# A change to a kernel

A Trainium2 kernel in raw Bass. Each change is traced through the code before it is run; then its result is given, and at the end why.

## The inputs

From the reference program:

~~~python
kernel_name = 'mk_seq_preln_d4_jaxref_r8_4867f0'
~~~

The reference program's inputs, by name, type and shape:

~~~text
L0_attn_x: float32 [32, 256, 128]
L0_attn_Wq: float32 [4, 128, 128]
L0_attn_bq: float32 [4, 128]
L0_attn_Wk: float32 [4, 128, 128]
L0_attn_bk: float32 [4, 128]
L0_attn_Wv: float32 [4, 128, 128]
L0_attn_bv: float32 [4, 128]
L0_attn_Wo: float32 [4, 128, 128]
L0_attn_bo: float32 [4, 128]
L0_attn_ln1_s: float32 [4, 128]
L0_attn_ln1_b: float32 [4, 128]
L0_attn_W1: float32 [4, 128, 512]
L0_attn_b1: float32 [4, 512]
L0_attn_W2: float32 [4, 512, 128]
L0_attn_b2: float32 [4, 128]
L0_attn_ln2_s: float32 [4, 128]
L0_attn_ln2_b: float32 [4, 128]
L0_ffn_weight: float32 [128, 128]
L0_ffn_bias: float32 [128]
L0_ffn_lora_A: float32 [8, 8, 128]
L0_ffn_lora_B: float32 [8, 128, 8]
L0_ffn_gate_w: float32 [8, 128]
L0_ffn_gate_b: float32 [8]
L1_attn_W_DQ: float32 [64, 8]
L1_attn_W_UQ: float32 [8, 64]
L1_attn_W_DKV: float32 [128, 8]
L1_attn_W_UKV: float32 [16, 128]
L1_attn_W_QR: float32 [64, 8]
L1_attn_W_KR: float32 [64, 8]
L1_attn_W_O: float32 [8, 8]
L1_attn_q_norm_w: float32 [8]
L1_attn_k_norm_w: float32 [8]
L1_ffn_gate_weight: float32 [8, 128]
L1_ffn_W1: float32 [8, 128, 512]
L1_ffn_b1: float32 [8, 512]
L1_ffn_W2: float32 [8, 512, 128]
L1_ffn_b2: float32 [8, 128]
L1_ffn_Ws1: float32 [128, 512]
L1_ffn_bs1: float32 [512]
L1_ffn_Ws2: float32 [512, 128]
L1_ffn_bs2: float32 [128]
L2_attn_Wq: float32 [128, 128]
L2_attn_Wk: float32 [128, 128]
L2_attn_Wv: float32 [128, 128]
L2_attn_Wb: float32 [128, 16]
L2_attn_Wo: float32 [128, 128]
L2_attn_ln1: float32 [128]
L2_attn_ln2: float32 [128]
L2_attn_Wg: float32 [128, 512]
L2_attn_Wu: float32 [128, 512]
L2_attn_Wd: float32 [512, 128]
L2_ffn_W_r: float32 [128, 128]
L2_ffn_W_k: float32 [128, 128]
L2_ffn_W_v: float32 [128, 128]
L2_ffn_mu_r: float32 [128]
L2_ffn_mu_k: float32 [128]
L3_attn_W_DQ: float32 [128, 32]
L3_attn_b_DQ: float32 [32]
L3_attn_W_UQ: float32 [32, 1024]
L3_attn_b_UQ: float32 [1024]
L3_attn_W_DKV: float32 [128, 32]
L3_attn_b_DKV: float32 [32]
L3_attn_W_UK: float32 [32, 1024]
L3_attn_b_UK: float32 [1024]
L3_attn_W_UV: float32 [32, 1024]
L3_attn_b_UV: float32 [1024]
L3_attn_W_QR: float32 [32, 256]
L3_attn_b_QR: float32 [256]
L3_attn_W_KR: float32 [128, 32]
L3_attn_b_KR: float32 [32]
L3_attn_W_O: float32 [1024, 128]
L3_attn_b_O: float32 [128]
L3_ffn_gate_w: float32 [16, 128]
L3_ffn_gate_bias: float32 [16]
L3_ffn_w1: float32 [16, 64, 128]
L3_ffn_w2: float32 [16, 128, 64]
L3_ffn_w3: float32 [16, 64, 128]
L3_ffn_ws1: float32 [64, 128]
L3_ffn_ws2: float32 [128, 64]
L3_ffn_ws3: float32 [64, 128]
~~~

## The kernel

This version passes the check below. Parts that the changes do not touch are left out, as marked.

~~~python
from contextlib import ExitStack
import concourse.bass as bass
from concourse import mybir
FP32 = mybir.dt.float32
I32 = mybir.dt.int32
ACT = mybir.ActivationFunctionType
ALU = mybir.AluOpType
AX = mybir.AxisListType
P = 128
B, S = 32, 256
TOK = B * S
C = 512
SEQ = C // S
# ... lines 14 to 18 left out
class Stage:
# ... lines 20 to 28 left out
    def sbuf(self, name, shape, dtype=FP32):
        return self.stack.enter_context(self.nc.sbuf_tensor(f"{self.name}_{name}", shape, dtype))
    def psum(self, name, shape, dtype=FP32):
        return self.stack.enter_context(self.nc.psum_tensor(f"{self.name}_{name}", shape, dtype))
# ... lines 33 to 44 left out
    def wait(self, n=None):
# ... lines 46 to 54 left out
def make_constants(nc, k):
    with Stage(nc, "const") as st:
        zeroed, ident_done = st.sem("zeroed"), st.sem("ident_done")
        with nc.Block() as block:
            @block.gpsimd
            def _(pool):
# ... lines 61 to 63 left out
                nc.gpsimd.memset(k.ident[:, :], 0.0).then_inc(zeroed, 1)
                pool.wait_ge(zeroed, 2)
                nc.gpsimd.affine_select(out=k.ident[:, :], in_=k.ident[:, :], compare_op=ALU.not_equal,
# ... lines 67 to 87 left out
        mm = nc.tensor.matmul(var_ps[:, t:t + 1], square[:, t * P:(t + 1) * P], k.mean[:, 0:1],
                              start=True, stop=True)
    mm.then_inc(ns.var_ready, 1)
def norm_pe_spread(nc, pe, k, ns, at, rstd, spread_ps):
    pe.wait_ge(ns.rstd_ready, at)
    for t in range(TPC):
        mm = nc.tensor.transpose(spread_ps[:, t * P:(t + 1) * P], rstd[:, t:t + 1].to_broadcast([P, P]),
                                 k.ident[:, :])
# ... lines 96 to 116 left out
    for _ in range(3):
# ... lines 118 to 120 left out
def l0_attention(nc, k, w_dram, x):
    NB, FF, HT = 4, 512, 4
    LN_PER_TRIP = 1 + 2 * NB
    with Stage(nc, "l0a") as st:
        ncol = w_dram.shape[1]
# ... lines 126 to 137 left out
        two = range(STREAMS)
# ... lines 139 to 154 left out
        bank = [[st.psum(f"ps{s}{j}", [P, C]) for j in range(4)] for s in two]
# ... lines 156 to 318 left out
def bcast(ap, axis, n):
    a = ap.unsqueeze(axis)
    shape = list(a.shape)
    shape[axis] = n
    return a.to_broadcast(shape)
# ... lines 324 to 334 left out
def l0_ffn(nc, k, w_dram, x):
    E, R, TOPK, SCALING = 8, 8, 2, 2.0
    ER = E * R
    with Stage(nc, "l0f") as st:
        w = st.sbuf("w", [P, w_dram.shape[1]])
        o = 0
        cuts = []
# ... lines 342 to 346 left out
        two = range(STREAMS)
# ... lines 348 to 356 left out
        gx = [st.sbuf(f"gx{s}", [P, TPC, E, R]) for s in two]
# ... lines 358 to 362 left out
        bank = [[st.psum(f"ps{s}{j}", [P, C]) for j in range(4)] for s in two]
# ... lines 364 to 376 left out
        with nc.Block() as block:
# ... lines 378 to 381 left out
            def _(pe):
                pe.wait_ge(loaded, 16)
                with pe.Fori(0, TRIPS) as trip:
# ... lines 385 to 401 left out
                    for s in two:
                        pe.wait_ge(gates_ready, t2 + s + 1)
                        for t in range(TPC):
                            mm = nc.tensor.matmul(bank[s][0][0:ER, t * P:(t + 1) * P],
                                                  gx[s][:, t, :, :].rearrange("p e r -> p (e r)"),
                                                  k.ident[:, :], start=True, stop=True)
# ... lines 408 to 412 left out
            def _(act):
                with act.Fori(0, TRIPS) as trip:
# ... lines 415 to 417 left out
                    for s in two:
                        act.wait_ge(xa_ready, t2 + s + 1)
                        nc.scalar.activation(xa[s][:, :], bank[s][2][0:ER, :], ACT.Copy).then_inc(xa_copied, 1)
# ... lines 421 to 424 left out
            def _(dve):
                dve.sem_inc(done, 1)
                dve.wait_ge(loaded, 16)
                with dve.Fori(0, TRIPS) as trip:
# ... lines 429 to 436 left out
                    for s in two:
                        dve.wait_ge(logits_ready, t2 + s + 1)
                        ps = bank[s][1][:, 0:TPC * E].rearrange("p (t e) -> p t e", e=E)
                        ch.wait(ch.mark(nc.vector.tensor_tensor(lg[s][:, :, :], ps, bcast(gate_b, 1, TPC), ALU.add)))
# ... lines 441 to 446 left out
                    for s in two:
# ... lines 448 to 454 left out
                        nc.vector.tensor_copy(gx[s][:, :, :, :], bcast(gates[s][:, :, :], 3, R)).then_inc(gates_ready, 1)
# ... lines 456 to 470 left out
def l1_attention(nc, k, w_dram, x):
    H, HD, EPS = 16, 8, 1.1920929e-07
    G, J, W = 8, 2, 64
# ... lines 474 to 476 left out
    RING = 6
# ... lines 478 to 484 left out
    with Stage(nc, "l1a") as st:
        w = st.sbuf("w", [P, w_dram.shape[1]])
        cuts, o = {}, 0
        for name, rows, width in (("dq", 64, P), ("uq", 64, P), ("dkv", P, P), ("uk", P, P), ("kr", 64, P),
                                  ("qr", 64, P), ("uv", HD, P), ("o", HD, P), ("qw", P, 1), ("kw", P, 1)):
# ... lines 490 to 497 left out
        selmax = st.sbuf("selmax", [P, G, J, W], BF16)
# ... lines 499 to 501 left out
        identb = st.sbuf("identb", [P, P], BF16)
# ... lines 503 to 518 left out
        negT = st.sbuf("negT", [3 * H, S], BF16)
        probs = [st.sbuf(f"probs{b}", [P, UNITS, C]) for b in range(SEQ)]
        rsum = st.sbuf("rsum", [P, C])
        bank = [st.psum(f"ps{j}", [P, C]) for j in range(8)]
        loaded, const_step, const_ready = st.sem("loaded"), st.sem("const_step"), st.sem("const_ready")
# ... lines 524 to 552 left out
        ROUNDS_Q = [(1, g, 2, S) for g in range(0, G, 2)] + [(0, g, 4, P) for g in range(0, G, 4)]
        ROUNDS_K = [(0, g, 2, S) for g in range(0, G, 2)] + [(1, g, 4, P) for g in range(0, G, 4)]
        heads_v = vm[:, :, :, :].rearrange("p t f (i w) -> p t f i w", w=STEP)
        with nc.Block() as block:
# ... lines 557 to 560 left out
            def _(pool):
                pool.sem_inc(ticked, 1)
                for m, v in ((block8, 1.0), (mean8, 1.0 / HD), (one_row, 0.0), (vm, 0.0), (selmax, 0.0),
                             (mask, 0.0), *((m, 0.0) for m in selk + selq)):
                    full = m[tuple(slice(None) for _ in m.shape)]
                    nc.gpsimd.memset(full, v).then_inc(const_step, 1)
                nc.gpsimd.tensor_copy(identb[:, :], k.ident[:, :]).then_inc(const_step, 1)
# ... lines 568 to 576 left out
                for sel, parts in ((selk, PART_K), (selq, PART_Q)):
                    for c, part in enumerate(parts):
                        if part is not None:
                            select(sel[part][:, :, :, c * HD:(c + 1) * HD], [[-J * HD, G], [-HD, J], [-1, HD]],
                                   1, 0, ALU.not_equal, 1.0)
                select(selmax[:, :, :, MAX_ROW:MAX_ROW + 3], [[-J, G], [-1, J], [-H, 3]], 1, 0, ALU.not_equal, 1.0)
# ... lines 583 to 587 left out
                nc.gpsimd.memset(tick[:, :], 0.0).then_inc(const_ready, 1)
# ... lines 589 to 605 left out
            def _(act):
                def front(c):
                    norm_act_square(nc, act, ns, c + 1, cen[:, :], sq[:, :])
                    for j, (copy, square) in enumerate(((qc, sqq), (kc, sqk))):
                        act.wait_ge(qkr_ready, c * 3 + j + 1)
                        nc.scalar.activation(square[:, :], bank[j][:, :], ACT.Square)
                        nc.scalar.activation(copy[:, :], bank[j][:, :], ACT.Copy).then_inc(qk_copied, 1)
                    for i, (part, rest) in enumerate(((kparts[0], ke), (qparts[0], qc), (kparts[1], ke), (qparts[1], qc))):
                        act.wait_ge(rest_ready, c * 6 + i + 1)
                        nc.scalar.activation(part[:, :], rest[:, :], ACT.Copy).then_inc(part_ready, 1)
                def spreads(c):
                    act.wait_ge(v_ready, c + 1)
                    v = bank[5][:, :].rearrange("p (t h d) -> p t h d", t=TPC, h=H)
                    nc.scalar.activation(heads_v[:, :, 0, :, 0:HD], v[:, :, 0:HALF, :], ACT.Copy)
                    nc.scalar.activation(heads_v[:, :, 1, :, P // 2:P // 2 + HD], v[:, :, HALF:H, :],
                                         ACT.Copy).then_inc(v_copied, 1)
# ... lines 622 to 626 left out
                def chunk(c, last):
                    act.wait_ge(negT_ps, c * SEQ + 1)
                    nc.scalar.activation(negT[:, :], bank[6][0:3 * H, 0:S], ACT.Copy).then_inc(negT_ready, 1)
                    for u in range(ALL):
                        if u == UNITS:
                            act.wait_ge(negT_ps, c * SEQ + 2)
                            nc.scalar.activation(negT[:, :], bank[6][0:3 * H, 0:S], ACT.Copy).then_inc(negT_ready, 1)
                        act.wait_ge(scoreT_ready, c * ALL + u + 1)
                        nc.scalar.activation(probs[u // UNITS][:, u % UNITS, :], bank[u % RING][:, :],
# ... lines 636 to 639 left out
                    nc.scalar.activation(rsum[0:P // 2, :], bank[6][P // 2:P, :], ACT.Copy)
                    nc.scalar.activation(rsum[P // 2:P, :], bank[7][0:P // 2, :], ACT.Copy).then_inc(rsum_ready, 1)
                    if not last:
                        spreads(c + 1)
                act.wait_ge(const_ready, 1)
# ... lines 645 to 650 left out
            def _(dve):
                dve.sem_inc(done, 1)
                dve.wait_ge(loaded, 16)
                dve.wait_ge(const_ready, 1)
# ... lines 655 to 664 left out
                def front(c):
# ... lines 666 to 680 left out
                    for i, (rest, part, out) in enumerate(((ke, kparts[0], ke), (qc, qparts[0], qc),
                                                           (ke, kparts[1], kparts[2]), (qc, qparts[1], qparts[2]))):
                        dve.wait_ge(part_ready, c * 4 + i + 1)
                        nc.vector.tensor_tensor(out[:, :], rest[:, :], part[:, :], ALU.subtract).then_inc(rest_ready, 1)
# ... lines 685 to 693 left out
                def chunk(c, last):
                    ch = Chain(dve, attn_step, c, SEQ * 3 + 2)
                    def maxima(b):
                        for u in range(UNITS):
# ... lines 698 to 701 left out
                            nc.vector.tensor_reduce(mx[:, b * 2 + qt, h0:h0 + (g - 1) * J + 1:J],
                                                    bank[n % RING][:, :].rearrange("p (g c) -> p g c", g=g),
                                                    AX.X, ALU.max).then_inc(max_done, 1)
                        two = slice(2 * b, 2 * b + 2)
# ... lines 706 to 712 left out
                    def with_maxima(b):
                        for i in range(G // 2):
                            dve.wait_ge(negpad_ps, c * (SEQ * G // 2) + b * (G // 2) + i + 1)
                            q = qpad[:, 2 * i:2 * i + 2, b * S:(b + 1) * S]
# ... lines 717 to 726 left out
                    lo, hi = slice(0, P // 2), slice(P // 2, P)
# ... lines 728 to 740 left out
            def _(pe):
                pe.wait_ge(loaded, 16)
                for b, (l, r) in enumerate((("dq", "uq"), ("dkv", "uk"), ("kr", "qr"), ("uv", "o"))):
# ... lines 744 to 747 left out
                pe.wait_ge(const_ready, 1)
                def front(step, c):
# ... lines 750 to 767 left out
                    else:
                        pe.wait_ge(rmsx_ready, c + 1)
                        for t in range(2 * TPC):
                            mm = nc.tensor.transpose(bank[t // TPC][:, t % TPC * P:(t % TPC + 1) * P],
                                                     rmsx[:, t, :, :].rearrange("p h d -> p (h d)"), k.ident[:, :])
                        mm.then_inc(rspread_ready, 1)
                def spreads(c):
# ... lines 775 to 778 left out
                    for i in range(SPREADS):
# ... lines 780 to 786 left out
                        for part in range(3):
                            mm = nc.tensor.matmul(bank[i % SPREAD_RING][:, :],
                                                  sel[part][:, i % G, :, :].rearrange("p j w -> p (j w)"),
                                                  parts[part][:, :], start=part == 0, stop=part == 2)
                        mm.then_inc(pad_ps, 1)
                def chunk(c, last):
                    def scores_for_maxima(b, rounds):
                        for r in rounds:
                            qt, g0, gn, cols = ROUNDS_Q[r]
                            for g in range(gn):
                                for j in range(J):
                                    n = b * UNITS + r * J + j
                                    if g == 0 and n >= RING:
                                        pe.wait_ge(max_done, c * ALL + n - RING + 1)
                                    rows, t0 = slice(W * j, W * j + W), b * S
                                    nc.tensor.matmul(bank[n % RING][:, g * cols:(g + 1) * cols],
                                                     qpad[rows, g0 + g, t0 + qt * P:t0 + qt * P + P],
                                                     kpad[rows, g0 + g, t0:t0 + cols], start=g == 0, stop=False)
                            for j in range(J):
                                own = bank[(b * UNITS + r * J + j) % RING][:, :].rearrange("p (g c) -> p g c", g=gn)
                                nc.tensor.matmul(own[:, :, cols - P:cols], identb[:, :], mask[:, 0:gn, :],
                                                 start=False, stop=True).then_inc(score_ready, 1)
                    def turn_maxima(b):
# ... lines 810 to 814 left out
                        for t in range(2):
                            mm = nc.tensor.matmul(bank[6][0:3 * H, t * P:(t + 1) * P],
                                                  negparts[:, 2 * b + t, :, :].rearrange("p a h -> p (a h)"),
                                                  identb[:, :], start=True, stop=True)
                        mm.then_inc(negT_ps, 1)
                    def spread_maxima(b):
                        pe.wait_ge(negT_ready, c * SEQ + b + 1)
                        for i in range(G // 2):
                            if i >= 2:
                                pe.wait_ge(qmax_ready, c * (SEQ * G // 2) + b * (G // 2) + i - 1)
                            for g in range(2):
                                mm = nc.tensor.matmul(bank[7 - i % 2][:, g * S:(g + 1) * S],
                                                      selmax[0:3 * H, 2 * i + g, :, :].rearrange("p j w -> p (j w)"),
                                                      negT[:, :], start=True, stop=True)
                            mm.then_inc(negpad_ps, 1)
                    def scores(b, rounds):
                        for r in rounds:
                            kt, g0, gn, cols = ROUNDS_K[r]
                            for g in range(gn):
                                for j in range(J):
                                    n = b * UNITS + r * J + j
                                    rows, t0 = slice(W * j, W * j + W), b * S
                                    if g == 0 and n >= RING:
                                        pe.wait_ge(exp_done, c * ALL + n - RING + 1)
                                    elif g == 0:
                                        pe.wait_ge(max_done, c * ALL + ALL - RING + n + 1)
                                    if r == 0 and g == 0 and j == 0:
                                        pe.wait_ge(qmax_ready, (c * SEQ + b + 1) * (G // 2))
                                    mm = nc.tensor.matmul(bank[n % RING][:, g * cols:(g + 1) * cols],
                                                          kpad[rows, g0 + g, t0 + kt * P:t0 + kt * P + P],
                                                          qpad[rows, g0 + g, t0 + kt * P:t0 + S],
# ... lines 846 to 861 left out
                    for n in range(SEQ * H):
# ... lines 863 to 870 left out
                        first = probs[b][:, (g // 2) * J + j, (g % 2) * S:(g % 2 + 1) * S]
                        second = probs[b][:, 8 + (g // 4) * J + j, (g % 4) * P:(g % 4 + 1) * P]
                        nc.tensor.matmul(bank[6 + half][:, b * S:(b + 1) * S], vm[:, 2 * b, half, i * P:(i + 1) * P],
                                         first, start=b == 0 and i == 0, stop=False)
                        mm = nc.tensor.matmul(bank[6 + half][:, b * S + P:(b + 1) * S],
# ... lines 876 to 886 left out
def l1_ffn(nc, k, w_dram, x):
    E, F, FT = 8, 512, 4
# ... lines 889 to 893 left out
    with Stage(nc, "l1f") as st:
        w = st.sbuf("w", [P, w_dram.shape[1]])
        o = 0
        def cut(width, shape=None, **dims):
# ... lines 898 to 900 left out
            return a.rearrange(shape, **dims) if shape else a
# ... lines 902 to 907 left out
        two = range(STREAMS)
# ... lines 909 to 922 left out
        before = st.sbuf("before", [P, P])
# ... lines 924 to 931 left out
        bank = [st.psum(f"ps{j}", [P, C]) for j in range(8)]
# ... lines 933 to 955 left out
        with nc.Block() as block:
# ... lines 957 to 980 left out
            def _(act):
                act.wait_ge(loaded, 16)
                with act.Fori(0, TRIPS) as trip:
# ... lines 984 to 986 left out
                    for s in two:
                        act.wait_ge(ns.normed_ready, t2 + s + 1)
                        nc.scalar.activation(chunk_of(n_all, trip, s), nb[s][:, :], ACT.Copy).then_inc(copied, 1)
                act.wait_ge(shifted_ready, 1)
                nc.scalar.activation(ex[:, :, :], lg[:, :, :], ACT.Exp).then_inc(exp_ready, 1)
                with act.Fori(0, NCH) as trip:
                    for e in range(EX):
                        if e < E:
# ... lines 995 to 997 left out
                            nc.scalar.activation(gs[:, e % 2, :], bank[6 + e % 2][:, :], ACT.Copy).then_inc(gs_ready, 1)
# ... lines 999 to 1091 left out
            def _(pe):
# ... lines 1093 to 1118 left out
                with pe.Fori(0, NCH) as trip:
# ... lines 1120 to 1127 left out
                    for e in range(EX):
                        if e < E:
# ... lines 1130 to 1133 left out
                            for t in range(TPC):
                                mm = nc.tensor.transpose(bank[6 + e % 2][:, t * P:(t + 1) * P],
                                                         gch[0][:, t, e:e + 1].to_broadcast([P, P]), k.ident[:, :])
# ... lines 1137 to 1154 left out
def l2_attention(nc, k, w_dram, x):
    H, HD, F, FT = 16, 8, 512, 4
    EPS = 1e-6
    BG, BL = 8, 4
    with ExitStack() as outer:
        w = outer.enter_context(nc.sbuf_tensor("l2a_w", [P, w_dram.shape[1]], FP32))
# ... lines 1161 to 1163 left out
        cuts, o = {}, 0
# ... lines 1165 to 1171 left out
def l2_project(nc, k, w_dram, x, w, cuts, n_all, scratch, beta_dram, H, HD, EPS):
    with Stage(nc, "l2p") as st:
        two = range(STREAMS)
# ... lines 1175 to 1188 left out
        bank = [[st.psum(f"ps{s}{j}", [P, C]) for j in range(4)] for s in two]
# ... lines 1190 to 1202 left out
        with nc.Block() as block:
# ... lines 1204 to 1236 left out
            def _(act):
                with act.Fori(0, TRIPS) as trip:
# ... lines 1239 to 1241 left out
                    for s in two:
                        act.wait_ge(ns.normed_ready, t2 + s + 1)
                        nc.scalar.activation(sq[s][:, :], nb[s][:, :], ACT.Square).then_inc(rs.square_ready, 1)
                        nc.scalar.activation(chunk_of(n_all, trip, s), nb[s][:, :], ACT.Copy).then_inc(n_copied, 1)
# ... lines 1246 to 1294 left out
            def _(pe):
# ... lines 1296 to 1298 left out
                with pe.Fori(0, TRIPS) as trip:
# ... lines 1300 to 1313 left out
                    for s in two:
                        pe.wait_ge(rs.rms_ready, t2 + s + 1)
                        for t in range(TPC):
                            mm = nc.tensor.transpose(bank[s][0][:, t * P:(t + 1) * P],
                                                     rstd[s][:, t:t + 1].to_broadcast([P, P]), k.ident[:, :])
# ... lines 1319 to 1332 left out
                    for s in two:
                        pe.wait_ge(l2x_ready, t2 + s + 1)
                        for t in range(2 * TPC):
                            mm = nc.tensor.transpose(bank[s][t // TPC][:, t % TPC * P:(t % TPC + 1) * P],
                                                     rmsx[s][:, t, :, :].rearrange("p d h -> p (d h)"), k.ident[:, :])
                        mm.then_inc(l2spread_ready, 1)
def l2_recurrence(nc, k, scratch, beta_dram, H, HD, BG, BL):
    STEPS = 4
    RING = 2 * STEPS
    SV = BL * HD
    SS = SV * HD
    with Stage(nc, "l2r") as st:
        q, kk, v = (st.sbuf(n, [P, HD, BL, S]) for n in ("q", "k", "v"))
        beta = st.sbuf("beta", [P, BL, S])
        states = st.sbuf("states", [P, RING, BL, HD, HD])
        prod = st.sbuf("prod", [P, BL, HD, HD])
        upd = st.sbuf("upd", [P, BL, HD, HD])
        seen = st.sbuf("seen", [P, BL, HD])
# ... lines 1351 to 1363 left out
        with nc.Block() as block:
            @block.sync
            def _(sp):
# ... lines 1367 to 1371 left out
                sp.wait_ge(out_ready, S // STEPS + 1)
# ... lines 1373 to 1376 left out
            def _(dve):
                nc.vector.memset(states[:, RING - 1, :, :, :], 0.0).then_inc(state_ready, 1)
# ... lines 1379 to 1381 left out
                with dve.Fori(0, S // RING) as trip:
                    ch = Chain(dve, dve_step, trip, RING * 5)
                    for i in range(RING):
                        t = trip * RING + i
# ... lines 1386 to 1389 left out
                        old, new = states[:, (i - 1) % RING, :, :, :], states[:, i, :, :, :]
# ... lines 1391 to 1403 left out
            def _(pool):
# ... lines 1405 to 1407 left out
                with pool.Fori(0, S // RING) as trip:
                    ch = Chain(pool, pool_step, trip, 2 * 4)
                    for half in range(2):
                        t0 = trip * RING + half * STEPS
# ... lines 1412 to 1429 left out
def l2_output(nc, k, x, cuts, n_all, o_dram, FT, EPS):
    with Stage(nc, "l2o") as st:
        two = range(STREAMS)
# ... lines 1433 to 1439 left out
        bank = [[st.psum(f"ps{s}{j}", [P, C]) for j in range(4)] for s in two]
# ... lines 1441 to 1451 left out
        with nc.Block() as block:
# ... lines 1453 to 1506 left out
            def _(pe):
                with pe.Fori(0, TRIPS) as trip:
# ... lines 1509 to 1519 left out
                    for s in two:
                        pe.wait_ge(rs.rms_ready, t2 + s + 1)
                        for t in range(TPC):
                            mm = nc.tensor.transpose(bank[s][0][:, t * P:(t + 1) * P],
                                                     rms[s][:, t:t + 1].to_broadcast([P, P]), k.ident[:, :])
# ... lines 1525 to 1548 left out
def l2_ffn(nc, k, w_dram, x):
    with Stage(nc, "l2f") as st:
        w = st.sbuf("w", [P, w_dram.shape[1]])
        w_r, w_k, w_v = (w[:, j * P:(j + 1) * P] for j in range(3))
        mu_r, mu_k = w[:, 3 * P:3 * P + 1], w[:, 3 * P + 1:3 * P + 2]
        two = range(STREAMS)
        cen, sq, diff, xr, xk, r, kact = ([st.sbuf(f"{n}{s}", [P, C]) for s in two]
                                          for n in ("cen", "sq", "diff", "xr", "xk", "r", "kact"))
        nz = [st.sbuf(f"nz{s}", [P, SEQ, S + 1]) for s in two]
        vareps, rstd = ([st.sbuf(f"{n}{s}", [P, TPC]) for s in two] for n in ("vareps", "rstd"))
        bank = [[st.psum(f"ps{s}{j}", [P, C]) for j in range(4)] for s in two]
# ... lines 1560 to 1570 left out
        with nc.Block() as block:
# ... lines 1572 to 1575 left out
            def _(pool):
# ... lines 1577 to 1579 left out
                with pool.Fori(0, TRIPS) as trip:
# ... lines 1581 to 1583 left out
                    for s in two:
                        pool.wait_ge(ns.normed_ready, t2 + s + 1)
                        nc.gpsimd.tensor_tensor(seqs(diff[s][:, :]), nz[s][:, :, 1:S + 1], nz[s][:, :, 0:S],
# ... lines 1587 to 1601 left out
            def _(dve):
# ... lines 1603 to 1605 left out
                with dve.Fori(0, TRIPS) as trip:
                    t2 = trip * STREAMS
                    for s in two:
                        norm_dve_centre(nc, dve, ns, t2 + s + 1, chunk_of(x, trip, s), bank[s][0][:, :], cen[s][:, :])
                    for s in two:
                        norm_dve_vareps(nc, dve, ns, t2 + s + 1, bank[s][1][:, :], vareps[s][:, :], 1e-5)
                    for s in two:
                        norm_dve_scale(nc, dve, ns, t2 + s + 1, seqs(cen[s][:, :]), 1.0, seqs(bank[s][0][:, :]),
                                       nz[s][:, :, 1:S + 1])
                    for s in two:
                        dve.wait_ge(diff_ready, t2 + s + 1)
                        for dst, mu in ((xk, mu_k), (xr, mu_r)):
                            nc.vector.scalar_tensor_tensor(seqs(dst[s][:, :]), seqs(diff[s][:, :]), mu, nz[s][:, :, 0:S],
                                                           ALU.mult, ALU.add).then_inc(mix_ready, 1)
                    for s in two:
                        dve.wait_ge(v_ready, t2 + s + 1)
                        dve.wait_ge(r_ready, t2 + s + 1)
                        nc.vector.tensor_tensor(r[s][:, :], r[s][:, :], bank[s][2][:, :], ALU.mult).then_inc(out_ready, 1)
                    for s in two:
                        dve.wait_ge(out_ready, t2 + s + 1)
                        xs = chunk_of(x, trip, s)
                        nc.vector.tensor_tensor(xs, xs, r[s][:, :], ALU.add).then_inc(done, 1)
            @block.tensor
            def _(pe):
                pe.wait_ge(loaded, 16)
                with pe.Fori(0, TRIPS) as trip:
                    t2 = trip * STREAMS
                    pe.wait_ge(done, t2 + 1)
                    for s in two:
                        norm_pe_mean(nc, k, ns, chunk_of(x, trip, s), bank[s][0][:, :])
                    for s in two:
                        norm_pe_var(nc, pe, k, ns, t2 + s + 1, sq[s][:, :], bank[s][1][:, :])
                    for s in two:
                        norm_pe_spread(nc, pe, k, ns, t2 + s + 1, rstd[s][:, :], bank[s][0][:, :])
                    for s in two:
                        for i, (wt, src, b) in enumerate(((w_k, xk, 1), (w_r, xr, 0))):
                            pe.wait_ge(mix_ready, (t2 + s) * 2 + i + 1)
                            nc.tensor.matmul(bank[s][b][:, :], wt, src[s][:, :], start=True, stop=True).then_inc(proj_ready, 1)
                    for s in two:
                        pe.wait_ge(kact_ready, t2 + s + 1)
                        nc.tensor.matmul(bank[s][2][:, :], w_v, kact[s][:, :], start=True, stop=True).then_inc(v_ready, 1)
def l3_attention(nc, k, w_dram, x):
    NH, DK, L, R = 8, 128, 32, 32
    QA, KA = L + 1, L + R + 1
    SCALE = 1.0 / float(DK + R) ** 0.5
    HP = NH // 2
    UNITS = SEQ * 2 * HP
    SU = UNITS // SEQ
    RING = 4
    HG = NH // 4
    VAR = 4
    QUERY_BANKS = (0, 2, 3)
    FRONT_AT = {2: 0, 5: 1, 8: 2, 11: 3}
    with Stage(nc, "l3a") as st:
        w = st.sbuf("w", [P, w_dram.shape[1]])
        cuts, o = {}, 0
        for name, width in (("uq", NH * QA), ("uk", NH * QA), ("qr", NH * R), ("dq", L), ("dkv_kr", L + R),
                            ("uv", NH * P), ("o", NH * P), ("b_dq", 1), ("b_k", 1), ("b_uv", NH), ("b_o", 1),
# ... lines 1664 to 1683 stand in the diff
        bank = [st.psum(f"ps{j}", [P, C]) for j in range(8)]
        loaded, const_ready = st.sem("loaded"), st.sem("const_ready")
        folded_ps, folded = st.sem("folded_ps"), st.sem("folded")
        ns = NormSems(st)
        small_ready = st.sem("small_ready")
        cq_ready = st.sem("cq_ready")
        key_ready = st.sem("key_ready")
        lat_ready = st.sem("lat_ready")
        lat_copied = st.sem("lat_copied")
        q_ready = st.sem("q_ready")
        q_copied = st.sem("q_copied")
        score_ready = st.sem("score_ready")
        max_done = st.sem("max_done")
        neg_ready = st.sem("neg_ready")
        negT_ps = st.sem("negT_ps")
        negT_ready = st.sem("negT_ready")
        scoreT_ready = st.sem("scoreT_ready")
        exp_done = st.sem("exp_done")
        ctx_ready = st.sem("ctx_ready")
        rsum_ready = st.sem("rsum_ready")
        dve_step = st.sem("dve_step")
        ctxT_ready = st.sem("ctxT_ready")
        out_ready = st.sem("out_ready")
        done = st.sem("done")
        lat_v = lat[:, :, :].rearrange("p t (v w) -> p t v w", v=VAR)
        with nc.Block() as block:
            @block.sync
            def _(sp):
                sp.dma_start(w[:, :], w_dram).then_inc(loaded, 16)
# ... lines 1713 to 1730 stand in the diff
            @block.scalar
            def _(act):
                def front(c):
                    act.wait_ge(small_ready, c * 2 + 1)
                    nc.scalar.activation(cq[0:L, :], bank[2][0:L, :], ACT.Identity, bias=cuts["b_dq"][0:L, :]).then_inc(cq_ready, 1)
                    act.wait_ge(small_ready, c * 2 + 2)
                    nc.scalar.activation(key[0:L + R, :], bank[3][0:L + R, :], ACT.Identity,
                                         bias=cuts["b_k"][0:L + R, :]).then_inc(key_ready, 1)
                def row_sums(c, b):
                    act.wait_ge(ctx_ready, c * SEQ + b + 1)
                    nc.scalar.activation(rsum[0:P // 2, b, :], bank[4 + 2 * b][P // 2:P, :], ACT.Copy)
                    nc.scalar.activation(rsum[P // 2:P, b, :], bank[5 + 2 * b][0:P // 2, :], ACT.Copy).then_inc(rsum_ready, 1)
# ... lines 1743 to 1755 stand in the diff
                    if not last:
                        norm_act_square(nc, act, ns, c + 2, cen[:, :], sq[:, :])
                    row_sums(c, 0)
                    if not last:
                        front(c + 1)
                    row_sums(c, 1)
# ... lines 1762 to 1768 stand in the diff
                with act.Fori(0, NCH - 1) as trip:
                    chunk(trip, False)
                chunk(NCH - 1, True)
            @block.vector
# ... lines 1773 to 1785 stand in the diff
                    nc.vector.tensor_copy(vo[:, g, :], bank[4 + g][:, 0:P])
                dve.wait_ge(folded_ps, NH + HG + 1)
                nc.vector.tensor_tensor(bias[:, :], bank[6][:, 0:1], cuts["b_o"], ALU.add).then_inc(folded, 1)
                dve.wait_ge(folded, NH + 1)
                def norm(c):
                    norm_dve_centre(nc, dve, ns, c + 1, chunk_at(x, c), bank[0][:, :], cen[:, :])
                    norm_dve_vareps(nc, dve, ns, c + 1, bank[1][:, :], vareps[:, :], 1e-5)
                    norm_dve_scale(nc, dve, ns, c + 1, cen[:, :], 1.0, bank[0][:, :], n_[:, :])
                def latents(c):
                    dve.wait_ge(lat_ready, c + 1)
                    nc.vector.tensor_tensor(lat_v[:, :, :, 0:L],
                                            bcast(bank[1][:, 0:TPC * L].rearrange("p (t c) -> p t c", c=L), 2, VAR),
                                            bcast(bcast(cuts["b_dkv"], 1, VAR), 1, TPC),
                                            ALU.add).then_inc(lat_copied, 1)
                def chunk(c, last):
                    ch = Chain(dve, dve_step, c, SEQ * 4)
                    def context(b):
                        dve.wait_ge(rsum_ready, c * SEQ + b + 1)
                        ch.wait(ch.mark(nc.vector.reciprocal(rsum[:, b, :], rsum[:, b, :])))
                        for e, rows in enumerate((slice(0, P // 2), slice(P // 2, P))):
                            op = nc.vector.tensor_tensor(ctxT[rows, :, b * S:(b + 1) * S],
                                                         bank[4 + 2 * b + e][rows, :].rearrange("p (g q) -> p g q", g=HG),
                                                         rsum[rows, b, :].rearrange("p (g q) -> p g q", g=HG), ALU.mult)
                        op.then_inc(ctxT_ready, 1)
                    for u in range(UNITS):
                        t, hp, b = u // HP, u % HP, u // SU
                        dve.wait_ge(score_ready, c * UNITS + u + 1)
                        nc.vector.tensor_reduce(mx[:, t, 2 * hp:2 * hp + 2],
                                                bank[u % RING][:, :].rearrange("p (h c) -> p h c", h=2),
                                                AX.X, ALU.max).then_inc(max_done, 1)
                        if u % SU == SU - 1:
                            two = slice(2 * b, 2 * b + 2)
                            dve.wait_ge(max_done, c * UNITS + u + 1)
                            ch.wait(ch.mark(nc.vector.tensor_scalar(negparts[:, two, 0, :], mx[:, two, :], -1.0, None, ALU.mult)))
                            ch.wait(ch.mark(nc.vector.scalar_tensor_tensor(negrest[:, two, :], mx[:, two, :], -1.0,
                                                                           negparts[:, two, 0, :], ALU.mult, ALU.subtract)))
                            ch.wait(ch.mark(nc.vector.tensor_copy(negparts[:, two, 1, :], negrest[:, two, :])))
                            nc.vector.tensor_tensor(negparts[:, two, 2, :], negrest[:, two, :], negparts[:, two, 1, :],
                                                    ALU.subtract).then_inc(neg_ready, 1)
                    if not last:
                        norm(c + 1)
                    context(0)
                    if not last:
                        latents(c + 1)
                    context(1)
                    ch.close()
                    dve.wait_ge(out_ready, c + 1)
                    xs = chunk_at(x, c)
                    nc.vector.scalar_tensor_tensor(xs, bank[4][:, :], bias[:, :], xs, ALU.add, ALU.add).then_inc(done, 1)
                norm(0)
                latents(0)
                with dve.Fori(0, NCH - 1) as trip:
                    chunk(trip, False)
                chunk(NCH - 1, True)
            @block.tensor
            def _(pe):
                pe.wait_ge(loaded, 16)
                for h in range(NH):
                    if h >= 4:
                        pe.wait_ge(folded, h - 3)
                    nc.tensor.matmul(bank[h % 4][0:QA, 0:QA], cuts["uq"][:, h * QA:(h + 1) * QA],
                                     cuts["uk"][:, h * QA:(h + 1) * QA], start=True, stop=True).then_inc(folded_ps, 1)
                for g in range(HG):
                    for j in range(4):
                        h = g * 4 + j
                        mm = nc.tensor.matmul(bank[4 + g][:, 0:P], cuts["uv"][:, h * P:(h + 1) * P],
                                              cuts["o"][:, h * P:(h + 1) * P], start=j == 0, stop=j == 3)
                    mm.then_inc(folded_ps, 1)
                for h in range(NH):
                    mm = nc.tensor.matmul(bank[6][:, 0:1], cuts["o"][:, h * P:(h + 1) * P], cuts["b_uv"][:, h:h + 1],
# ... lines 1856 to 1862 stand in the diff
                    elif step == 1:
                        norm_pe_var(nc, pe, k, ns, c + 1, sq[:, :], bank[1][:, :])
                    elif step == 2:
                        norm_pe_spread(nc, pe, k, ns, c + 1, rstd[:, :], bank[0][:, :])
                    else:
                        pe.wait_ge(ns.normed_ready, c + 1)
                        nc.tensor.matmul(bank[2][0:L, :], cuts["dq"], n_[:, :], start=True, stop=True).then_inc(small_ready, 1)
                        nc.tensor.matmul(bank[3][0:L + R, :], cuts["dkv_kr"], n_[:, :], start=True,
                                         stop=True).then_inc(small_ready, 1)
                def queries(c):
                    for t in range(TPC):
                        mm = nc.tensor.matmul(bank[1][:, t * L:(t + 1) * L], n_[:, t * P:(t + 1) * P],
                                              cuts["dkv_kr"][:, 0:L], start=True, stop=True)
                    mm.then_inc(lat_ready, 1)
                    pe.wait_ge(cq_ready, c + 1)
                    pe.wait_ge(key_ready, c + 1)
# ... lines 1879 to 1885 stand in the diff
                        for u in units:
                            t, hp, b = u // HP, u % HP, u // SU
                            if u >= RING:
                                pe.wait_ge(max_done, c * UNITS + u - RING + 1)
                            for i in range(2):
                                mm = nc.tensor.matmul(bank[u % RING][:, i * S:(i + 1) * S], qe[:, 2 * hp + i, t * P:(t + 1) * P],
                                                      key[:, b * S:(b + 1) * S], start=True, stop=True)
                            mm.then_inc(score_ready, 1)
                    def turn_maxima(b):
                        pe.wait_ge(neg_ready, c * SEQ + b + 1)
                        for t in range(2):
                            mm = nc.tensor.matmul(bank[6 + b][0:3 * NH, t * P:(t + 1) * P],
                                                  negparts[:, 2 * b + t, :, :].rearrange("p a h -> p (a h)"),
                                                  identb[:, :], start=True, stop=True)
                        mm.then_inc(negT_ps, 1)
                    def scores(units):
                        for u in units:
                            t, hp, b = u // HP, u % HP, u // SU
                            if u >= RING:
                                pe.wait_ge(exp_done, c * UNITS + u - RING + 1)
                            else:
                                pe.wait_ge(max_done, c * UNITS + UNITS - RING + u + 1)
                            if u % SU == 0:
                                pe.wait_ge(negT_ready, c * SEQ + b + 1)
# ... lines 1910 to 1916 stand in the diff
                    pe.wait_ge(q_copied, (c + 1) * NH)
                    scores_for_maxima(range(SU + 4))
                    turn_maxima(0)
                    scores_for_maxima(range(SU + 4, UNITS))
                    scores(range(4))
                    turn_maxima(1)
                    scores(range(4, UNITS))
                    pe.wait_ge(done, c + 1)
                    for n in range(SEQ * NH):
                        b, h = divmod(n, NH)
                        g, e, j = h // 4, h // 2 % 2, h % 2
                        if h == 0:
                            pe.wait_ge(exp_done, c * UNITS + (b + 1) * SU)
                        if not last and n in FRONT_AT:
                            if n == 2:
                                pe.wait_ge(exp_done, (c + 1) * UNITS)
                            front(FRONT_AT[n], c + 1)
                        for kt in range(2):
                            v = 2 * e + j
                            mm = nc.tensor.matmul(bank[4 + 2 * b + e][:, g * S:(g + 1) * S],
                                                  lat[:, 2 * b + kt, v * P:(v + 1) * P],
                                                  probs[:, (2 * b + kt) * HP + h // 2, h % 2 * S:(h % 2 + 1) * S],
                                                  start=g == 0 and j == 0 and kt == 0, stop=g == HG - 1 and j == 1 and kt == 1)
                        if h == NH - 1:
                            mm.then_inc(ctx_ready, 1)
                    if not last:
                        queries(c + 1)
                    pe.wait_ge(ctxT_ready, (c + 1) * SEQ)
                    for g in range(HG):
                        mm = nc.tensor.matmul(bank[4][:, :], vo[:, g, :], ctxT[:, g, :], start=g == 0, stop=g == HG - 1)
                    mm.then_inc(out_ready, 1)
                for step in range(4):
                    front(step, 0)
                queries(0)
                with pe.Fori(0, NCH - 1) as trip:
                    chunk(trip, False)
                chunk(NCH - 1, True)
def l3_ffn(nc, k, w_dram, x):
    E, INTER, GROUPS, TOPG, TOPK = 16, 64, 4, 2, 4
    PER = E // GROUPS
    PAIRS = E // 2
    STEPS = PAIRS + 1
    with Stage(nc, "l3f") as st:
        w = st.sbuf("w", [P, w_dram.shape[1]])
        cuts, o = {}, 0
        for name, width in (("gate", E), ("w1", E * INTER), ("w3", E * INTER), ("w2", PAIRS * P),
                            ("s1", INTER), ("s3", INTER), ("s2", P), ("gbias", E)):
            cuts[name] = w[:, o:o + width]
            o += width
        two = range(STREAMS)
        expand = st.sbuf("expand", [E, PAIRS, 2, INTER])
        cen, sq, n_ = ([st.sbuf(f"{n}{s}", [P, C]) for s in two] for n in ("cen", "sq", "n"))
        vareps, rstd = ([st.sbuf(f"{n}{s}", [P, TPC]) for s in two] for n in ("vareps", "rstd"))
        th, so, sb_, comb, rank = ([st.sbuf(f"{n}{s}", [P, TPC, E]) for s in two]
                                   for n in ("th", "so", "sb", "comb", "rank"))
        gm, grank = ([st.sbuf(f"{n}{s}", [P, TPC, GROUPS]) for s in two] for n in ("gm", "grank"))
        gt, eq = ([st.sbuf(f"{n}{s}", [P, TPC, E, E]) for s in two] for n in ("gt", "eq"))
        combT = [st.sbuf(f"combT{s}", [E, C]) for s in two]
        hid = [st.sbuf(f"hid{s}", [P, 2, C]) for s in two]
        bank = [[st.psum(f"ps{s}{j}", [P, C]) for j in range(4)] for s in two]
# ... lines 1977 to 1990 left out
        with nc.Block() as block:
# ... lines 1992 to 2005 left out
            def _(act):
                with act.Fori(0, TRIPS) as trip:
# ... lines 2008 to 2014 left out
                    for s in two:
                        act.wait_ge(combT_ready, t2 + s + 1)
                        nc.scalar.activation(combT[s][:, :], bank[s][2][0:E, :], ACT.Copy).then_inc(combT_copied, 1)
# ... lines 2018 to 2026 left out
            def _(dve):
                dve.sem_inc(done, 1)
                dve.wait_ge(loaded, 16)
                with dve.Fori(0, TRIPS) as trip:
# ... lines 2031 to 2056 left out
                    for p in range(STEPS):
                        for s in two:
                            n = trip * STEPS + p
                            rows = P if p < PAIRS else INTER
                            hp = hid[s][0:rows, p % 2, :]
                            dve.wait_ge(inner_ready[s], n * 3 + 3)
                            dve.wait_ge(silu_ready[s], n + 1)
                            if p < PAIRS:
                                nc.vector.tensor_tensor(hp, hp, bank[s][1][0:rows, :], ALU.mult).then_inc(prod_ready[s], 1)
                                dve.wait_ge(prod_ready[s], trip * PAIRS + p + 1)
                                nc.vector.tensor_tensor(hp, hp, bank[s][2][0:rows, :], ALU.mult).then_inc(hid_ready[s], 1)
                            else:
                                nc.vector.tensor_tensor(hp, hp, bank[s][1][0:rows, :], ALU.mult).then_inc(hid_ready[s], 1)
# ... lines 2070 to 2075 left out
            def _(pe):
                pe.wait_ge(loaded, 16)
                pe.wait_ge(const_step, 2)
                with pe.Fori(0, TRIPS) as trip:
# ... lines 2080 to 2093 left out
                    for s in two:
                        pe.wait_ge(comb_ready, t2 + s + 1)
                        for t in range(TPC):
                            mm = nc.tensor.matmul(bank[s][2][0:E, t * P:(t + 1) * P], comb[s][:, t, :], k.ident[:, :],
# ... lines 2098 to 2131 left out
def build(nc, args, out, stages):
    with ExitStack() as ctx:
# ... lines 2134 to 2136 left out
        k.ident = ctx.enter_context(nc.sbuf_tensor("identity", [P, P], FP32))
# ... lines 2138 to 2159 left out
def layouts(i):
    import numpy as np
    cat = lambda parts: np.ascontiguousarray(np.concatenate(parts, axis=1))
    lhs = lambda a: np.transpose(a, (1, 0, 2)).reshape(a.shape[1], -1)
# ... lines 2164 to 2170 left out
    rows = lambda a: np.concatenate([a, np.zeros((P - a.shape[0],) + a.shape[1:], a.dtype)])
# ... lines 2172 to 2187 left out
    by_dim = lambda m: m.reshape(m.shape[0], 16, 8).transpose(0, 2, 1).reshape(m.shape[0], -1)
# ... lines 2189 to 2194 left out
    by_head = lambda m: m.reshape(m.shape[0], 8, P).transpose(2, 1, 0)
# ... lines 2196 to 2209 left out
def kernel(**inputs):
# ... lines 2211 to 2215 left out
    args = {n: nc.dram_tensor(f"in_{n}", a.shape, FP32, kind="ExternalInput").ap() for n, a in arrays.items()}
# ... lines 2217 to 2219 left out
    return np.ascontiguousarray(np.asarray(r.results[0]["out_xt"]).T).reshape(B, S, P)
~~~

## The check

Each version is built for the chip and then run in the instruction-level simulator with its race detector on. The run must end, and the outputs must be finite and agree with the reference within bounds. A version can fail by a data race, a semaphore race, a deadlock, NaN or inf, wrong values, a read of memory that it has not written, or a refusal by the build. The simulator fills memory that was never written with NaN and refuses most reads of bytes that still belong to an earlier tile.

## Change 1, to the kernel above

~~~diff
--- before.py
+++ after.py
@@ -1664,20 +1664,20 @@
                             ("b_dkv", L)):
             cuts[name] = w[:, o:o + width]
             o += width
-        gmat = st.sbuf("gmat", [QA, NH, KA])
+        gmat = st.sbuf("gmat", [P, NH, P])
         vo = st.sbuf("vo", [P, HG, P])
         bias = st.sbuf("bias", [P, 1])
         cen, sq, n_ = (st.sbuf(n, [P, C]) for n in ("cen", "sq", "n"))
         vareps, rstd = (st.sbuf(n, [P, TPC]) for n in ("vareps", "rstd"))
-        cq = st.sbuf("cq", [QA, C])
-        key = st.sbuf("key", [KA, C])
+        cq = st.sbuf("cq", [P, C])
+        key = st.sbuf("key", [P, C])
         lat = st.sbuf("lat", [P, TPC, VAR * (P + L)])
-        qe = st.sbuf("qe", [KA, NH, C])
+        qe = st.sbuf("qe", [P, NH, C])
         identb = st.sbuf("identb", [P, P], BF16)
         selmax = st.sbuf("selmax", [P, NH, P], BF16)
         mx, negrest = st.sbuf("mx", [P, TPC, NH]), st.sbuf("negrest", [P, TPC, NH])
         negparts = st.sbuf("negparts", [P, TPC, 3, NH], BF16)
-        negT = st.sbuf("negT", [3 * NH, C], BF16)
+        negT = st.sbuf("negT", [P, C], BF16)
         probs = st.sbuf("probs", [P, UNITS, C])
         rsum = st.sbuf("rsum", [P, SEQ, C])
         ctxT = st.sbuf("ctxT", [P, HG, C])
@@ -1713,18 +1713,21 @@
             @block.gpsimd
             def _(pool):
                 nc.gpsimd.memset(selmax[:, :, :], 0.0).then_inc(const_ready, 1)
-                nc.gpsimd.memset(lat[:, :, :], 0.0).then_inc(const_ready, 1)
-                pool.wait_ge(const_ready, 2)
+                for m in (lat, gmat, cq, key, negT):
+                    nc.gpsimd.memset(m[tuple(slice(None) for _ in m.shape)], 0.0).then_inc(const_ready, 1)
+                pool.wait_ge(const_ready, 6)
                 for part in range(3):
                     nc.gpsimd.affine_select(out=selmax[:, :, :], in_=selmax[:, :, :], compare_op=ALU.not_equal,
                                             fill=1.0, base=-NH * part, pattern=[[-1, NH], [0, P]],
                                             channel_multiplier=1).then_inc(const_ready, 1)
-                    pool.wait_ge(const_ready, 3 + part)
+                    pool.wait_ge(const_ready, 7 + part)
                 nc.gpsimd.memset(lat_v[:, :, 0:2, 2 * L:3 * L], 1.0)
                 nc.gpsimd.memset(lat_v[:, :, 1:3, 3 * L:4 * L], 1.0)
-                nc.gpsimd.tensor_copy(identb[:, :], k.ident[:, :])
-                nc.gpsimd.memset(cq[:, :], 1.0)
-                nc.gpsimd.memset(key[:, :], 1.0).then_inc(const_ready, 1)
+                nc.gpsimd.tensor_copy(identb[:, :], k.ident[:, :]).then_inc(const_ready, 1)
+                pool.wait_ge(const_ready, 10)
+                nc.gpsimd.memset(cq[L:QA, :], 1.0).then_inc(const_ready, 1)
+                pool.wait_ge(const_ready, 11)
+                nc.gpsimd.memset(key[L + R:KA, :], 1.0).then_inc(const_ready, 1)
                 norm_pool_rstd(nc, pool, k, ns, 1, vareps[:, :], rstd[:, :])
                 with pool.Fori(0, NCH - 1) as trip:
                     norm_pool_rstd(nc, pool, k, ns, trip + 2, vareps[:, :], rstd[:, :])
@@ -1743,13 +1746,13 @@
                 def queries(c):
                     for h in range(NH):
                         act.wait_ge(q_ready, c * NH + h + 1)
-                        nc.scalar.activation(qe[:, h, :], bank[QUERY_BANKS[h % 3]][0:KA, :], ACT.Copy).then_inc(q_copied, 1)
+                        nc.scalar.activation(qe[:, h, :], bank[QUERY_BANKS[h % 3]][:, :], ACT.Copy).then_inc(q_copied, 1)
                 def chunk(c, last):
                     for u in range(UNITS):
                         if u % SU == 0:
                             b = u // SU
                             act.wait_ge(negT_ps, c * SEQ + b + 1)
-                            nc.scalar.activation(negT[:, b * S:(b + 1) * S], bank[6 + b][0:3 * NH, 0:S],
+                            nc.scalar.activation(negT[0:3 * NH, b * S:(b + 1) * S], bank[6 + b][0:3 * NH, 0:S],
                                                  ACT.Copy).then_inc(negT_ready, 1)
                         act.wait_ge(scoreT_ready, c * UNITS + u + 1)
                         nc.scalar.activation(probs[:, u, :], bank[u % RING][:, :], ACT.Exp).then_inc(exp_done, 1)
@@ -1762,7 +1765,7 @@
                     if not last:
                         queries(c + 1)
                 act.wait_ge(loaded, 16)
-                act.wait_ge(const_ready, 6)
+                act.wait_ge(const_ready, 12)
                 norm_act_square(nc, act, ns, 1, cen[:, :], sq[:, :])
                 front(0)
                 queries(0)
@@ -1773,13 +1776,13 @@
             def _(dve):
                 dve.sem_inc(done, 1)
                 dve.wait_ge(loaded, 16)
-                dve.wait_ge(const_ready, 6)
+                dve.wait_ge(const_ready, 12)
                 for h in range(NH):
                     dve.wait_ge(folded_ps, h + 1)
                     ps = bank[h % 4]
-                    nc.vector.tensor_scalar(gmat[:, h, 0:L], ps[0:QA, 0:L], SCALE, None, ALU.mult)
-                    nc.vector.tensor_scalar(gmat[:, h, L + R:KA], ps[0:QA, L:QA], SCALE, None, ALU.mult)
-                    nc.vector.tensor_scalar(gmat[:, h, L:L + R], cuts["qr"][0:QA, h * R:(h + 1) * R], SCALE, None,
+                    nc.vector.tensor_scalar(gmat[0:QA, h, 0:L], ps[0:QA, 0:L], SCALE, None, ALU.mult)
+                    nc.vector.tensor_scalar(gmat[0:QA, h, L + R:KA], ps[0:QA, L:QA], SCALE, None, ALU.mult)
+                    nc.vector.tensor_scalar(gmat[0:QA, h, L:L + R], cuts["qr"][0:QA, h * R:(h + 1) * R], SCALE, None,
                                             ALU.mult).then_inc(folded, 1)
                 for g in range(HG):
                     dve.wait_ge(folded_ps, NH + g + 1)
@@ -1856,7 +1859,7 @@
                                           start=h == 0, stop=h == NH - 1)
                 mm.then_inc(folded_ps, 1)
                 pe.wait_ge(folded, NH + 1)
-                pe.wait_ge(const_ready, 6)
+                pe.wait_ge(const_ready, 12)
                 def front(step, c):
                     if step == 0:
                         norm_pe_mean(nc, k, ns, chunk_at(x, c), bank[0][:, :])
@@ -1879,7 +1882,7 @@
                     for h in range(NH):
                         if h >= 3:
                             pe.wait_ge(q_copied, c * NH + h - 2)
-                        nc.tensor.matmul(bank[QUERY_BANKS[h % 3]][0:KA, :], gmat[:, h, :], cq[:, :], start=True,
+                        nc.tensor.matmul(bank[QUERY_BANKS[h % 3]][:, :], gmat[:, h, :], cq[:, :], start=True,
                                          stop=True).then_inc(q_ready, 1)
                 def chunk(c, last):
                     def scores_for_maxima(units):
@@ -1910,7 +1913,7 @@
                             nc.tensor.matmul(bank[u % RING][:, :], key[:, t * P:(t + 1) * P],
                                              qe[:, 2 * hp:2 * hp + 2, b * S:(b + 1) * S], start=True, stop=False)
                             for i in range(2):
-                                mm = nc.tensor.matmul(bank[u % RING][:, i * S:(i + 1) * S], selmax[0:3 * NH, 2 * hp + i, :],
+                                mm = nc.tensor.matmul(bank[u % RING][:, i * S:(i + 1) * S], selmax[:, 2 * hp + i, :],
                                                       negT[:, b * S:(b + 1) * S], start=False, stop=i == 1)
                             mm.then_inc(scoreT_ready, 1)
                     pe.wait_ge(lat_copied, c + 1)
~~~

### Trace

1. The hunks, in order.
   - Allocation: `gmat` goes from [33, 8, 65] to [128, 8, 128]. `cq`, `key`, `qe` and `negT` go from 33, 65, 65 and 24 rows to 128, with the same columns.
   - Pool: zero memsets for `lat`, `gmat`, `cq`, `key`, `negT`. The waits on `const_ready` become 6, 7..9, 10, 11. The one-rows become `cq[L:QA, :]` and `key[L + R:KA, :]`, with a final count of 12.
   - ACT: `qe` is copied from all 128 bank rows, `negT[0:3 * NH, ...]` is named explicitly, and the wait is 12.
   - DVE: the wait is 12, and `gmat[0:QA, ...]` is named in three writes.
   - PE: the wait is 12, the query matmul writes all 128 rows of banks 0, 2, 3, and `selmax[:, ...]` is used in the score sum.

2. Space. Only the bytes per partition matter. `gmat` goes from 8·65·4 = 2080 to 8·128·4 = 4096, so growth is 2016 bytes. The large items of the stage are `probs` 16·512·4 = 32768, `qe` 16384, `w` about 11.9 KB and `lat` 10240. The stage sums to roughly 99 KB, and an SBUF-resident x of 8192·4 = 32 KB may be added. That is far below the roughly 208 KiB usable, so there is no squeeze.

3. `const_ready` by hand. The `selmax` memset gives 1 and the five loop memsets give 2..6. `pool.wait_ge(const_ready, 6)` therefore needs all six. The three `affine_select` calls give 7, 8, 9, each followed by its own wait `7 + part`. The `identb` copy gives 10 and is waited for; `cq[L:QA]` gives 11 and is waited for; `key[L + R:KA]` gives 12. Only Pool increments, and the total equals the sum of all increments. Can any wait be met by a different set? No: each intermediate value has exactly one set of predecessors, and ACT, DVE and PE all wait for 12.

4. The two `lat_v` memsets carry no increment. Could a reader see them unfinished? They come after wait 9, so after the zeroing of `lat`, and they write disjoint columns: 64:96 of variants 0 and 1, and 96:128 of variants 1 and 2. The Trainium skill describes the Pool queue as strict FIFO per Q7 core. Each core that finishes the `identb` copy has finished its own share of both memsets, and the instruction's completion needs all eight cores. So count 10 covers them, and 12 covers 10.

5. Does the one-row write race the zero fill of the same tensor? `cq` is zeroed before wait 6, then row 32 is set. `key` is zeroed before wait 6, then row 64 is set. Both are behind waits. The start partitions 32 and 64 with one partition each lie on quadrant boundaries. ACT then writes `cq[0:L]`, rows 0..31, and `key[0:L + R]`, rows 0..63, after 12, so it never touches rows 32 or 64. The constants survive for every chunk.

6. `gmat` contents. DVE waits for 12, then writes rows 0..32: columns 0..31, column 64 (`L + R:KA`, one column from `ps[0:QA, L:QA]`) and columns 32..63. Rows 33..127 and columns 65..127 keep the Pool zeros. Is PE ahead of this? It waits `folded` >= 9, being eight head increments plus the bias one, before any `queries`. DVE's third write per head carries the increment, and the Vector queue is FIFO. Could the later DVE start deadlock PE's fold loop? PE's `folded >= h - 3` waits on DVE, DVE waits on Pool, and Pool waits on nobody before reaching 12. No cycle.

7. Query product. `gmat[:, h, :]` is K=128, M=128 and `cq` is K=128, N=512: 512 fp32 columns, one bank. Rows 33..127 contribute 0·0. Output rows 0..64 are the earlier sums and rows 65..127 are 0. ACT's copy then writes all of `qe`, so nothing unwritten remains. Every row of the bank read was written by that matmul with `start=True`.

8. Banks 0, 2, 3 now also have quadrant 3 written. Who else is there? In trip c, `front` step 0 for c+1 is reached at n == 2 after `exp_done (c + 1) * UNITS` = 16 for c=0, so all ACT score reads are over. Bank 0 is read by DVE's scale, and PE waits `normed_ready` before step 3. Banks 2 and 3 are read by ACT's `front`, and PE waits `cq_ready` and `key_ready` before the loop. For h=3, `q_copied >= c*8 + 1` covers head 0 in bank 0; for h=7, `c*8 + 5` covers head 4 in bank 2. The next chunk waits for `(c + 1) * NH`, and the last chunk issues no queries. Each order is whole-bank, so the added quadrant is covered.

9. Score sums. `qe` and `key` are contracted over 128 rows in both passes, and rows 65..127 are 0·0. Could `selmax` rows 24..127 hold ones? The select equates partition with 8·part + h, whose largest value is 2·8 + 7 = 23, so those rows stay 0. Could `negT` rows 24..127 be NaN, since 0·NaN would spoil the sum? They are zeroed by Pool under 12, and ACT rewrites only rows 0..23, for columns 0..255 then 256..511. Both bf16 operands have 128 rows. The output region and start/stop flags are unchanged.

10. Reuse across trips. ACT writes `qe` for c+1 only after `q_ready`, which follows PE's scores of c in matmul order. `key` for c+1 follows `small_ready`, also after those scores. `negT` for c+1 follows `negT_ps` of c+1, likewise issued after them; for b=1 the columns are disjoint from b=0. The wider reads are ended by the same events.

11. Builder form. `m[tuple(slice(None) for _ in m.shape)]` is the idiom of `l1_attention`. All five tensors exist before the Block, Pool touches no PSUM, and no printed wait on 6 by another engine remains.

12. Weighing. No fault was found in space, counts, contents or order. The riskiest new access is PE's read of `negT` rows 24..127 in the score sum. It is closed by the Pool memset inside the loop over `(lat, gmat, cq, key, negT)` together with `pe.wait_ge(const_ready, 12)`. The forecast is that the version runs to the end with the same values.

Verdict before the run: it passes the check (chance of passing: 94 in 100).

### Result

The version passed the check.

## Why change 1 passed

A near version failed with a data race:

~~~text
RaceCondition: Serialization hazard (Pool instruction with Q7 core 2 writing SBUF partitions 32-47 then Pool instruction with Q7 core 0 writing SBUF partitions 32-47): the earlier instruction is Pool instruction #1961 and engine Pool is only synchronized with Pool instructions through #1958 when the current instruction issues; two Q7 cores both reading, or both writing, the same 16 SBUF partitions at the same time can corrupt data and hang the Pool engine (seen on trn2 hardware). Make the Pool engine wait for the earlier instruction's completion before it issues the current one.
Earlier instruction:
[cut]
~~~

From that version to this one:

~~~diff
--- before.py
+++ after.py
@@ -1724,6 +1724,8 @@
                 nc.gpsimd.memset(lat_v[:, :, 0:2, 2 * L:3 * L], 1.0)
                 nc.gpsimd.memset(lat_v[:, :, 1:3, 3 * L:4 * L], 1.0)
-                nc.gpsimd.tensor_copy(identb[:, :], k.ident[:, :])
-                nc.gpsimd.memset(cq[L:QA, :], 1.0)
+                nc.gpsimd.tensor_copy(identb[:, :], k.ident[:, :]).then_inc(const_ready, 1)
+                pool.wait_ge(const_ready, 10)
+                nc.gpsimd.memset(cq[L:QA, :], 1.0).then_inc(const_ready, 1)
+                pool.wait_ge(const_ready, 11)
                 nc.gpsimd.memset(key[L + R:KA, :], 1.0).then_inc(const_ready, 1)
                 norm_pool_rstd(nc, pool, k, ns, 1, vareps[:, :], rstd[:, :])
@@ -1764,5 +1766,5 @@
                         queries(c + 1)
                 act.wait_ge(loaded, 16)
-                act.wait_ge(const_ready, 10)
+                act.wait_ge(const_ready, 12)
                 norm_act_square(nc, act, ns, 1, cen[:, :], sq[:, :])
                 front(0)
@@ -1775,5 +1777,5 @@
                 dve.sem_inc(done, 1)
                 dve.wait_ge(loaded, 16)
-                dve.wait_ge(const_ready, 10)
+                dve.wait_ge(const_ready, 12)
                 for h in range(NH):
                     dve.wait_ge(folded_ps, h + 1)
@@ -1858,5 +1860,5 @@
                 mm.then_inc(folded_ps, 1)
                 pe.wait_ge(folded, NH + 1)
-                pe.wait_ge(const_ready, 10)
+                pe.wait_ge(const_ready, 12)
                 def front(step, c):
                     if step == 0:
~~~

The riskiest place is the two one-partition memsets on Pool. The message gives the rule: two Q7 cores must not both write (or both read) the same 16 partitions at once. Cores are counted from the operand's start partition. `cq[L:QA, :]` starts at 32, so core 0 writes 32-47, which core 2 serves in any instruction on partitions 0 to 127. `key[L + R:KA, :]` puts core 0 on 64-79, core 4's share. Different tensors do not help, since the message speaks of partitions.

In the near version, two `lat_v` memsets and the `identb` copy followed the last Pool wait, then the `cq` memset. The message says #1961, synchronized through #1958. That fits, likely, the third of those three, the `identb` copy, against the `cq` memset.

This version gives the copy `.then_inc(const_ready, 1)` and adds `pool.wait_ge(const_ready, 10)`. Each core takes its instructions in order, so the copy's completion also covers the `lat_v` memsets. `pool.wait_ge(const_ready, 11)` then separates the two row memsets. After the `key` memset, `norm_pool_rstd` likely waits for DVE's `vareps`, and DVE starts only after `dve.wait_ge(const_ready, 12)`; its body is left out. The old full-height `cq` and `key` memsets started at partition 0, so each core kept its own partitions.

On a chip. No chip run of this version is shown, and a pass in the simulator leaves that open.

The trace in hindsight. The pass itself was argued by steps 3, 5 and 9, on counts and contents, which recount correctly. Step 3 records the wait at 10 that decides the case, and the one at 11, but only as arithmetic. Step 5 notes starts 32 and 64 as lying "on quadrant boundaries" and does not ask which Q7 core serves them. Step 12 names the `negT` read as the riskiest access, so the real risk, core 0 on another core's partitions, was left unweighed. Step 4 used the per-core order that also makes the wait at 10 cover the `lat_v` memsets. The result settles in the simulator the doubts on contents, the added bank quadrant and reuse across trips. The order before `norm_pool_rstd` rests on left-out lines, and the trace did not examine it.

To carry over. When a Pool instruction's operand changes its start partition, as in `cq[L:QA, :]`, work out which Q7 core serves each 16 partitions before and after, and look for a Pool wait on completion between the neighbours, even if they touch different tensors.
